# A change to a kernel

A Trainium2 kernel in raw Bass. Each change is traced through the code before it is run; then its result is given, and at the end why.

## The inputs

From the reference program:

~~~python
kernel_name = 'mk_gnn_resnorm_d1_gnn_r64_adf00f'
_drawn_inputs = setup_inputs
def setup_inputs(seed: int=0):
    np.random.seed(seed)
    _w = jnp.asarray
    def _rec_inputs():
        import jax
        import jax.numpy as jnp
        _gk = jax.random.key(seed)
        x = -0.0001006 + 1 * jax.random.normal(jax.random.fold_in(_gk, 1), (100000, 96), jnp.float32)
        src = jax.random.randint(jax.random.fold_in(_gk, 2), (50000,), 0, 100000, jnp.int32)
        dst = jnp.minimum((100000 * jax.random.uniform(jax.random.fold_in(_gk, 3), (50000,)) ** 2.0).astype(jnp.int32), 99999)
        _o = jnp.argsort(dst, stable=True)
        src = src[_o]
        dst = dst[_o]
        edge_attr_32 = 0.000196303 + 1.00016 * jax.random.normal(jax.random.fold_in(_gk, 11), (50000, 32), jnp.float32)
        return (x, src, dst, edge_attr_32)
    x, src, dst, edge_attr_32 = _rec_inputs()
    def _L0_gnn_setup():
        import jax, jax.numpy as jnp
        import numpy as np
        N, E = (50000, 12500)
        DIN = DOUT = 96
        DE = 32
        def _egnn_conv(x, src, dst, edge_attr, W_msg, W_edge, W_root, b):
            msg = x[src] @ W_msg + edge_attr @ W_edge
            agg = jax.ops.segment_max(msg, dst, num_segments=x.shape[0])
            agg = jnp.where(jnp.isneginf(agg), 0.0, agg)
            return agg + x @ W_root + b
        key = jax.random.key(seed)
        ks = jax.random.split(key, 10)
        rn = lambda k, sh, sc: jax.random.normal(k, sh, jnp.float32) * sc
        return {'X': rn(ks[0], (N, DIN), 1.0), 'edge_index': jax.random.randint(ks[1], (2, E), 0, N, jnp.int32), 'edge_attr': rn(ks[2], (E, DE), 1.0), 'W1_msg': rn(ks[3], (DIN, DOUT), DIN ** (-0.5)), 'W1_edge': rn(ks[4], (DE, DOUT), DE ** (-0.5)), 'W1_root': rn(ks[5], (DIN, DOUT), DIN ** (-0.5)), 'b1': jnp.zeros((DOUT,), jnp.float32), 'W2_msg': rn(ks[6], (DOUT, DOUT), DOUT ** (-0.5)), 'W2_edge': rn(ks[7], (DE, DOUT), DE ** (-0.5)), 'W2_root': rn(ks[8], (DOUT, DOUT), DOUT ** (-0.5)), 'b2': jnp.zeros((DOUT,), jnp.float32)}
    _L0_gnn_all = _L0_gnn_setup()
    _L0_gnn_in = {k: v for k, v in _L0_gnn_all.items() if k in ('W1_msg', 'W1_edge', 'W1_root', 'b1', 'W2_msg', 'W2_edge', 'W2_root', 'b2')}
    del _L0_gnn_all
    return {'x': x, 'src': src, 'dst': dst, 'edge_attr_32': edge_attr_32, 'L0_gnn_W1_msg': _L0_gnn_in['W1_msg'], 'L0_gnn_W1_edge': _L0_gnn_in['W1_edge'], 'L0_gnn_W1_root': _L0_gnn_in['W1_root'], 'L0_gnn_b1': _L0_gnn_in['b1'], 'L0_gnn_W2_msg': _L0_gnn_in['W2_msg'], 'L0_gnn_W2_edge': _L0_gnn_in['W2_edge'], 'L0_gnn_W2_root': _L0_gnn_in['W2_root'], 'L0_gnn_b2': _L0_gnn_in['b2']}
def setup_inputs(seed=0):
    import zlib
    import numpy as np
    out = dict(_drawn_inputs(seed))
    spreads = {'L0_gnn_b1': (0.0, 0.1), 'L0_gnn_b2': (0.0, 0.1)}
    factors = {}
    for name, (base, spread) in spreads.items():
        noise = np.random.default_rng([zlib.crc32(name.encode()), seed]).standard_normal(out[name].shape)
        drawn = base * np.exp(spread * noise) if base else spread * noise
        out[name] = jnp.asarray(drawn.astype(out[name].dtype))
    for name, factor in factors.items():
        out[name] = (out[name] * factor).astype(out[name].dtype)
    return out
~~~

## The kernel

This version passes the check below. Parts that the changes do not touch are left out, as marked.

~~~python
from contextlib import ExitStack
import concourse.bass as bass
from concourse import mybir
F32 = mybir.dt.float32
BF16 = mybir.dt.bfloat16
I32 = mybir.dt.int32
ALU = mybir.AluOpType
ACT = mybir.ActivationFunctionType
AX_X = mybir.AxisListType.X
P = 128
GROUP = 4
RI = 16
SB = P * RI
SPARE = 2 * SB
SLOPE = 0.01
EPS = 1e-5
BIG = 3.3895313892515355e38
DMA = 16
LAST = 6
META_STEPS = 21
NORM_STEPS = 3
BACK_STEP = 1
SCAN = GROUP * P
def gnn(nc, x, src, dst, edge_attr, weights, out):
    N, D = x.shape
    E, DE = edge_attr.shape
    K = D + DE
    NSB, E_LEFT = divmod(E, SB)
    NBL, N_LEFT = divmod(N, SB)
    EJ = 8
    EP, NP = E_LEFT // EJ, N_LEFT // RI
    assert K == P and EP * EJ == E_LEFT and NP * RI == N_LEFT and EP <= P and NP <= P
    assert NSB % 2 == 0 and NBL == 2 * NSB and NBL % LAST == 0
    HALF = RI // 2
    NG = RI // GROUP
    EG_LEFT = EJ // GROUP
    SB_USES = (NSB // 2 + 1, NSB // 2)
    EDGE_GROUPS = NSB * NG + EG_LEFT
    BLOCKS = NBL + 1
    MP = 125
    MC = E // MP
    assert MP * MC == E
    with ExitStack() as ctx:
        def sb(name, shape, dt):
            return ctx.enter_context(nc.sbuf_tensor(name, shape, dt))
        def psum(name, shape):
            return ctx.enter_context(nc.psum_tensor(name, shape, F32))
        def sem(name):
            return ctx.enter_context(nc.semaphore(name))
        def sems(name, n=2):
            return [sem(f"{name}{i}") for i in range(n)]
        root = [nc.dram_tensor(f"root{i}", (N + SPARE, D), F32, kind="Internal").ap() for i in range(2)]
        rows_to_dram = nc.dram_tensor("scatter_rows", (E,), I32, kind="Internal").ap()
        keep_dram = nc.dram_tensor("keep_row", (E,), BF16, kind="Internal").ap()
        needs_dram = nc.dram_tensor("needs_table", (BLOCKS, 2), I32, kind="Internal").ap()
# ... lines 56 to 64 left out
        src_now = sb("src_now", [P, 2, RI], I32)
        rows_now = sb("rows_now", [P, 2, RI], I32)
        stats = sb("stats", [P, RI, 6], F32)
        small = sb("small", [P, 2, 6, RI], F32)
        slopes = sb("slopes", [P, 1], F32)
        eps = sb("eps", [P, 1], F32)
        first = sb("first", [P, NSB + 1], I32)
        below = sb("below", [P, 2, NSB + 1], F32)
        share = sb("share", [P, 2, NSB + 1], F32)
        bound_i = sb("bound_i", [P, 1], I32)
        bound = sb("bound", [P, 1], F32)
        needs = sb("needs", [P, 2], I32)
        needs_f = sb("needs_f", [P, 2], F32)
        gathered = [shared[:, i * RI * K:(i + 1) * RI * K].rearrange("p (r k) -> p r k", k=K) for i in range(2)]
# ... lines 79 to 90 left out
        def meta(i, dt):
            a = flat[0:MP, meta_at - (i + 1) * MC:meta_at - i * MC]
            return a if dt is F32 else a.bitcast(dt)
        this_dst, next_dst, prev_dst, number = (meta(i, I32) for i in range(4))
# ... lines 95 to 105 left out
        preset, dst_in, meta_step, meta_out = sem("preset"), sem("dst_in"), sem("meta_step"), sem("meta_out")
        numbered, spare_zeroed = sem("numbered"), sem("spare_zeroed")
# ... lines 108 to 111 left out
        src_staged, rows_in, edges_turned = sems("src_staged"), sems("rows_in"), sems("edges_turned")
        attr_in, attr_placed = sem("attr_in"), sem("attr_placed")
        et_full, et_free, et_scaled = sems("et_full", NG - 1), sems("et_free"), sems("et_scaled")
        em_full, em_free = sem("em_full"), sem("em_free")
        keep_in, scan_part, scanned = sem("keep_in"), sem("scan_part"), sem("scanned")
        eb_full, eb_free = sem("eb_full"), sem("eb_free")
        pool_open = sem("pool_open")
        rows_staged = sems("rows_staged")
        staged, scattered = sems("staged"), [sems("scattered_a"), sems("scattered_b")]
        last_in, leaky_done = sems("last_in", 3), sem("leaky_done")
        y_full, y_free = sems("y_full", NG), [sems("y_free_a", NG), sems("y_free_b", NG)]
        vec_step, var_done, dev_done = sem("vec_step"), sem("var_done"), sem("dev_done")
        inverted, scaled = sem("inverted"), sem("scaled")
        out_stored = sems("out_stored")
        def blocks(a, width):
            return a[0:NBL * SB, :].rearrange("(b p r) d -> b p (r d)", p=P, r=width)
        def rows_left(a):
            return a[NBL * SB:N, :].rearrange("(p r) d -> p (r d)", r=RI)
# ... lines 130 to 138 left out
        dst_row = dst.rearrange("(a e) -> a e", a=1)
        LAYER_ROWS = ((NSB // 2 * RI + EJ) * DMA, NSB // 2 * RI * DMA)
        class Slot:
            def __init__(self, layer, it, odd):
                self.layer, self.odd, self.full = layer, odd, it is not None
                self.s = 2 * it + odd if self.full else NSB
                self.half = it if self.full else NSB // 2
                self.use = layer * SB_USES[odd] + self.half
                self.order = layer * (NSB + 1) + self.s
                self.ep, self.ej = (P, RI) if self.full else (EP, EJ)
                self.egroups = NG if self.full else EG_LEFT
                self.cols = self.ep * self.ej
                self.np = P if self.full else NP
                self.nblocks = 2 if self.full else 1
                self.ngroups = NG * self.nblocks
            def block(self, k):
                return 2 * self.s + k
            def block_use(self, k):
                return self.layer * (NSB + (1 if k == 0 else 0)) + self.s
            def ngroup_use(self, j):
                return self.layer * BLOCKS * (NG // 2) + self.block(j // NG) * (NG // 2) + (j % NG) // 2
            def root_use(self, j):
                return self.layer * BLOCKS + self.block(j // NG)
            def egroup_use(self, q):
                return self.layer * (EDGE_GROUPS // 2) + self.s * (NG // 2) + q // 2
            def egroup(self, q):
                return self.layer * EDGE_GROUPS + self.s * NG + q
            def rows(self):
                return self.layer * LAYER_ROWS[self.odd] + (self.half * RI + self.ej) * DMA
            def nodes_turned(self, j):
                if j % NG == NG - 1:
                    return block_turned[j // NG], self.block_use(j // NG) + 1
                return nt_full[j % NG], self.root_use(j) + 1
            def edges_turned(self, q):
                if q == self.egroups - 1:
                    return edges_turned[self.odd], self.use + 1
                return et_full[q], (self.order if q == 0 else self.layer * NSB + self.s) + 1
            def stages(self):
                if self.layer:
                    return SB_USES[self.odd] + (self.half + 1) * DMA
                return self.half + 1
            def scan_parts(self):
                return self.layer * (NSB * (NG - 1) + EG_LEFT - 1) + self.s * (NG - 1)
        def slots(body, eng, layer):
            for odd in range(2):
                body(Slot(layer, 0, odd))
            with eng.Fori(1, NSB // 2) as it:
                for odd in range(2):
                    body(Slot(layer, it, odd))
            body(Slot(layer, None, 0))
        def staggered(body, eng, layer):
            body(None, Slot(layer, 0, 0), None)
            body(Slot(layer, 0, 0), Slot(layer, 0, 1), None)
            body(Slot(layer, 0, 1), Slot(layer, 1, 0), Slot(layer, 0, 0))
            with eng.Fori(1, NSB // 2 - 1) as it:
                body(Slot(layer, it, 0), Slot(layer, it, 1), Slot(layer, it - 1, 1))
                body(Slot(layer, it, 1), Slot(layer, it + 1, 0), Slot(layer, it, 0))
            end = NSB // 2 - 1
            body(Slot(layer, end, 0), Slot(layer, end, 1), Slot(layer, end - 1, 1))
            body(Slot(layer, end, 1), Slot(layer, None, 0), Slot(layer, end, 0))
            body(Slot(layer, None, 0), None, Slot(layer, end, 1))
            body(None, None, Slot(layer, None, 0))
        def counts(t, n, back):
            groups = t.egroups if t else 0, n.ngroups if n else 0, back.egroups if back else 0
            return *groups, max(groups[0] + 1, groups[1] + 1, (BACK_STEP if t else 0) + groups[2])
        def stage(eng, t, copy):
            if isinstance(t.s, int) and t.s == 0:
                eng.wait_ge(block_turned[0], (t.layer + 1) * (NSB + 1))
                eng.wait_ge(block_turned[1], (t.layer + 1) * NSB)
            eng.wait_ge(eb_free, t.egroup(t.egroups))
            eng.wait_ge(scattered[t.layer][t.odd], t.half * RI * DMA)
            tiles = bass.ds(t.s * RI, t.ej)
            to, of = nodes_in[0:t.ep, t.odd, 0:t.ej * D], hold[0:t.ep, tiles, :].rearrange("p r d -> p (r d)")
            copy(to, of).then_inc(staged[t.odd], DMA if t.layer else 1)
        def root_to_sbuf(eng, t, j):
            bank, half = j % 2, (j % NG) // 2
            eng.wait_ge(no_full[bank], t.ngroup_use(j) + 1)
            if j % 2 == 0:
                eng.wait_ge(root_stored[half], DMA * t.root_use(j))
            at = slice((j % 2) * GROUP * D, (j % 2 + 1) * GROUP * D)
            to, of = root_out[0:t.np, half, at], no_ps[bank][0:t.np, 0:GROUP * D]
            return lambda copy: copy(to, of).then_inc(no_free[bank], 1)
        class Last:
            def __init__(self, it, k):
                it, k = it + k // LAST, k % LAST
                self.b = LAST * it + k
                self.use2, self.use3 = it * (LAST // 2) + k // 2, it * (LAST // 3) + k // 3
                self.k2, self.k3 = k % 2, k % 3
                self.full = not (isinstance(self.b, int) and self.b == NBL)
                self.n = P if self.full else NP
                self.there = not (isinstance(self.b, int) and self.b >= BLOCKS)
        def last_phase(eng, body):
            for k in range(LAST):
                body(0, k)
            with eng.Fori(1, NBL // LAST - 1) as it:
                for k in range(LAST):
                    body(it, k)
            for k in range(LAST + 1):
                body(NBL // LAST - 1, k)
        block = ctx.enter_context(nc.Block())
        @block.sync
        def _(sp):
            sp.dma_start(src_all[:, 0:NSB * RI].rearrange("p (s r) -> p s r", r=RI), src_full).then_inc(src_in, DMA)
            sp.wait_ge(preset, 1)
            sp.dma_start(src_all[0:EP, NSB * RI:NSB * RI + EJ], src_left).then_inc(src_in, DMA)
            for layer in range(2):
                w_msg, w_e, w_r, bias = weights[4 * layer:4 * layer + 4]
# ... lines 246 to 248 left out
                sp.dma_start(w_root[D:D + 1, layer, :], bias.rearrange("(a d) -> a d", a=1)).then_inc(weights_in, DMA)
            sp.dma_start(this_dst, dst.rearrange("(p c) -> p c", c=MC)).then_inc(dst_in, DMA)
            sp.wait_ge(preset, 3)
            last = (MP - 1) * MC
            sp.dma_start(next_dst[0:MP - 1, :], dst[1:last + 1].rearrange("(p c) -> p c", c=MC)).then_inc(dst_in, DMA)
            sp.dma_start(next_dst[MP - 1:MP, 0:MC - 1], dst_row[:, last + 1:E]).then_inc(dst_in, DMA)
            sp.dma_start(prev_dst[0:1, 1:MC], dst_row[:, 0:MC - 1]).then_inc(dst_in, DMA)
            sp.dma_start(prev_dst[1:MP, :], dst[MC - 1:E - 1].rearrange("(p c) -> p c", c=MC)).then_inc(dst_in, DMA)
            with nc.allow_non_contiguous_dma(reason="the first dst of each superblock"):
                sp.dma_start(first[0:BLOCKS, :], dst_row[:, 0:E:SB].to_broadcast([BLOCKS, NSB + 1])).then_inc(dst_in, DMA)
            sp.wait_ge(zeroed, 1)
            for layer in range(2):
                for i in range(SPARE // SB):
                    to = root[layer][N + i * SB:N + (i + 1) * SB, :].rearrange("(p r) d -> p (r d)", r=RI)
                    sp.dma_start(to, zero_rows).then_inc(spare_zeroed, DMA)
            sp.wait_ge(meta_step, META_STEPS)
            sp.dma_start(rows_to_dram.rearrange("(p c) -> p c", c=MC), target).then_inc(meta_out, DMA)
            sp.dma_start(keep_dram.rearrange("(p c) -> p c", c=MC), keep_all).then_inc(meta_out, DMA)
            sp.dma_start(needs_dram, needs[0:BLOCKS, :]).then_inc(meta_out, DMA)
            def loads(t):
                h = h_of[t.layer]
                for k in range(t.nblocks):
# ... lines 271 to 275 left out
                    if k == 0:
                        sp.wait_ge(attr_placed, t.order)
                        if t.full:
                            sp.dma_start(attr[:], attr_full[t.s]).then_inc(attr_in, DMA)
                        else:
                            sp.dma_start(attr[0:EP, 0:EJ * DE], attr_left).then_inc(attr_in, DMA)
            def load_rows(t):
                if t.layer:
                    stage(sp, t, sp.dma_start)
                sp.wait_ge(scattered[t.layer][t.odd], t.half * RI * DMA)
                if t.full:
                    sp.dma_start(rows_now[:, t.odd, :], to_full[t.s]).then_inc(rows_staged[t.odd], DMA)
                else:
                    sp.dma_start(rows_now[0:EP, t.odd, 0:EJ], to_left).then_inc(rows_staged[t.odd], DMA)
            for layer in range(2):
                slots(loads, sp, layer)
                slots(load_rows, sp, layer)
                if layer == 0:
                    for odd in range(2):
                        sp.wait_ge(scattered[0][odd], LAYER_ROWS[odd])
        @block.gpsimd
        def _(pool):
            nc.gpsimd.memset(ident[:], 0.0).then_inc(numbered, 1)
            pool.wait_ge(numbered, 1)
            nc.gpsimd.affine_select(out=ident[:], in_=ident[:], compare_op=ALU.not_equal, fill=1.0, base=0,
                                    pattern=[[-1, P]], channel_multiplier=1).then_inc(ident_done, 1)
            nc.gpsimd.iota(number, pattern=[[1, MC]], base=0, channel_multiplier=MC).then_inc(numbered, 1)
            nc.gpsimd.iota(bound_i[:], pattern=[[0, 1]], base=SB, channel_multiplier=SB).then_inc(numbered, 1)
            def gather(t):
                pool.wait_ge(src_staged[t.odd], t.layer * SB_USES[0] + t.half + 1)
                pool.wait_ge(edges_turned[t.odd], t.use)
                pool.sem_inc(pool_open, 1)
                for i in range(t.ej):
                    nc.gpsimd.indirect_dma_start(
                        out=gathered[t.odd][0:t.ep, i, 0:D], out_offset=None, in_=h_of[t.layer],
                        in_offset=bass.IndirectOffsetOnAxis(ap=src_now[0:t.ep, t.odd, i:i + 1], axis=0),
                    ).then_inc(rows_in[t.odd], DMA)
            def scatter(t):
                pool.wait_ge(staged[t.odd], t.stages())
                pool.wait_ge(rows_staged[t.odd], DMA * (t.use + 1))
                pool.sem_inc(pool_open, 1)
                for i in range(t.ej):
                    nc.gpsimd.indirect_dma_start(
                        out=root[t.layer],
                        out_offset=bass.IndirectOffsetOnAxis(ap=rows_now[0:t.ep, t.odd, i:i + 1], axis=0),
                        in_=nodes_in[0:t.ep, t.odd, i * D:(i + 1) * D], in_offset=None, compute_op=ALU.add,
                    ).then_inc(scattered[t.layer][t.odd], DMA)
            for layer in range(2):
                slots(gather, pool, layer)
                pool.wait_ge(spare_zeroed, 2 * (SPARE // SB) * DMA)
                for half in range(2):
                    pool.wait_ge(root_stored[half], (layer + 1) * BLOCKS * DMA)
                slots(scatter, pool, layer)
                for odd in range(2):
                    pool.wait_ge(scattered[layer][odd], LAYER_ROWS[odd])
        @block.tensor
        def _(pe):
            pe.wait_ge(ident_done, 1)
            pe.wait_ge(weights_in, 8 * DMA)
            pe.wait_ge(zeroed, 2)
            def turn_nodes(t, j):
                k, g, bank = j // NG, j % NG, j % 2
                if g == 0:
                    pe.wait_ge(block_in[k], DMA * (t.block_use(k) + 1))
                pe.wait_ge(nt_free[bank], t.ngroup_use(j))
                for i in range(GROUP):
                    at = (g * GROUP + i) * D
                    last = nc.tensor.transpose(nt_ps[bank][0:D, i * t.np:(i + 1) * t.np],
                                               nodes_in[0:t.np, k, at:at + D], ident[0:t.np, 0:t.np])
                last.then_inc(t.nodes_turned(j)[0], 1)
            def root_of(t, j):
                bank = j % 2
                pe.wait_ge(nt_free[bank], t.ngroup_use(j) + 1)
                pe.wait_ge(no_free[bank], t.ngroup_use(j))
                for i in range(GROUP):
                    last = nc.tensor.matmul(no_ps[bank][0:t.np, i * D:(i + 1) * D],
                                            nodes_t[0:D + 1, bank, i * t.np:(i + 1) * t.np],
                                            w_root[0:D + 1, t.layer, :], start=True, stop=True)
                last.then_inc(no_full[bank], 1)
            def turn_edges(t, q):
                bank = q % 2
                if q == 0:
                    pe.wait_ge(rows_in[t.odd], t.rows())
                    pe.wait_ge(attr_placed, t.order + 1)
                pe.wait_ge(et_free[bank], t.egroup_use(q))
                for i in range(GROUP):
                    last = nc.tensor.transpose(et_ps[bank][:, i * t.ep:(i + 1) * t.ep],
                                               gathered[t.odd][0:t.ep, q * GROUP + i, :], ident[0:t.ep, 0:t.ep])
                last.then_inc(t.edges_turned(q)[0], 1)
            def messages(t, q):
                bank = q % 2
                pe.wait_ge(et_free[bank], t.egroup_use(q) + 1)
                pe.wait_ge(em_free, t.egroup(q))
                ins = nc.tensor.matmul(em_ps[0:D, 0:GROUP * t.ep], w_edge[:, t.layer, :],
                                       edges_t[:, 0:GROUP * t.ep], start=True, stop=True)
                ins.then_inc(em_full, 1)
            def turn_back(t, q):
                pe.wait_ge(scanned, t.order + 1)
                pe.wait_ge(eb_free, t.egroup(q))
                for i in range(GROUP):
                    cols = msgs[t.odd][0:D, q * GROUP + i:t.cols:t.ej]
                    last = nc.tensor.transpose(eb_ps[0:t.ep, i * D:(i + 1) * D], cols, ident[0:D, 0:D])
                last.then_inc(eb_full, 1)
            def slot(t, n, back):
                egroups, ngroups, bgroups, steps = counts(t, n, back)
# ... lines 381 to 391 left out
                        turn_back(back, j - first_back)
            for layer in range(2):
                staggered(slot, pe, layer)
            pe.wait_ge(eb_free, 2 * EDGE_GROUPS)
            def add(it, k):
                t = Last(it, k)
                pe.wait_ge(leaky_done, t.b + 1)
                for g in range(NG):
                    pe.wait_ge(y_free[t.k2][g], t.use2)
                    cols = slice(g * GROUP * D, (g + 1) * GROUP * D)
                    y = y_ps[t.k2][g][0:t.n, 0:GROUP * D]
                    nc.tensor.matmul(y, ident[0:t.n, 0:t.n], last_x[t.k3][0:t.n, cols], start=True, stop=False)
                    nc.tensor.matmul(y, ident[0:t.n, 0:t.n], last_root[t.k3][0:t.n, cols], start=False,
                                     stop=True).then_inc(y_full[g], 1)
            last_phase(pe, add)
        @block.scalar
        def _(act):
            act.wait_ge(meta_out, 3 * DMA)
            def read_nodes(t, j):
                bank = j % 2
                act.wait_ge(*t.nodes_turned(j))
                act.wait_ge(no_full[bank], t.ngroup_use(j))
                cols = slice(0, GROUP * t.np)
                nc.scalar.activation(nodes_t[0:D, bank, cols], nt_ps[bank][0:D, cols], ACT.Copy,
                                     scale=SLOPE if t.layer else 1.0,
                                     ).then_inc((nt_scaled if t.layer else nt_free)[bank], 1)
            def read_edges(t, q):
                bank = q % 2
                act.wait_ge(*t.edges_turned(q))
                act.wait_ge(em_full, t.egroup(q))
                cols = slice(0, GROUP * t.ep)
                nc.scalar.activation(edges_t[:, cols], et_ps[bank][:, cols], ACT.Copy,
                                     scale=slopes[:, 0:1] if t.layer else 1.0,
                                     ).then_inc((et_scaled if t.layer else et_free)[bank], 1)
            def read_messages(t, q):
                act.wait_ge(em_full, t.egroup(q) + 1)
                if q == 0:
                    act.wait_ge(scanned, t.order)
                    view = keep_full[t.s] if t.full else keep_left
                    act.dma_start(keep[0:D, 0:t.cols], view.to_broadcast([D, t.cols])).then_inc(keep_in, DMA)
                to = msgs[t.odd][0:D, 0:t.cols].rearrange("d (p r) -> d p r", r=t.ej)[:, :, q * GROUP:(q + 1) * GROUP]
                nc.scalar.activation(to, em_ps[0:D, 0:GROUP * t.ep].rearrange("d (i p) -> d p i", i=GROUP),
                                     ACT.Copy).then_inc(em_free, 1)
            def read_root(t, j):
                root_to_sbuf(act, t, j)(nc.scalar.copy)
            def store_root(t, j):
                half = (j % NG) // 2
                act.wait_ge(no_free[0], t.ngroup_use(j - 1) + 1)
                act.wait_ge(no_free[1], t.ngroup_use(j) + 1)
                view = root[t.layer]
                at = slice(half * HALF * D, (half + 1) * HALF * D)
                if t.full:
                    to = blocks(view, RI)[t.block(j // NG)][:, at]
                else:
                    to = rows_left(view)[:, at]
                act.dma_start(to, root_out[0:t.np, half, :]).then_inc(root_stored[half], DMA)
            def slot(t, n, back):
                egroups, ngroups, bgroups, steps = counts(t, n, back)
# ... lines 450 to 460 left out
                            store_root(n, j - 2)
                    if t and j == 1:
                        store_root(t, t.ngroups - 1)
            for layer in range(2):
                staggered(slot, act, layer)
                if layer == 0:
                    slots(lambda t: stage(act, t, nc.scalar.copy), act, layer)
            act.wait_ge(eb_full, 2 * EDGE_GROUPS)
            def load(t, before=None):
                need = [act.value_load(needs_dram[bass.ds(t.b, 1), odd:odd + 1], min_val=1, max_val=LAYER_ROWS[odd])
                        for odd in range(2)]
                if before:
                    act.wait_ge(y_full[NG - 1], before.b + 1)
                for odd in range(2):
                    act.wait_ge(scattered[1][odd], need[odd])
                x_at = blocks(x, RI)[t.b] if t.full else rows_left(x)
                root_at = blocks(root[1], RI)[t.b] if t.full else rows_left(root[1])
                act.dma_start(last_root[t.k3][0:t.n, :], root_at).then_inc(last_in[t.k3], DMA)
                act.dma_start(last_x[t.k3][0:t.n, :], x_at).then_inc(last_in[t.k3], DMA)
            def deviation(t):
                act.wait_ge(var_done, t.b + 1)
                nc.scalar.activation(small[0:t.n, t.k2, 3, :], small[0:t.n, t.k2, 2, :], ACT.Sqrt,
                                     bias=eps[0:t.n, 0:1]).then_inc(dev_done, 1)
            def normalise(t, g):
                for i in range(GROUP):
                    r = g * GROUP + i
                    last = nc.scalar.activation(
                        last_out[t.k2][0:t.n, r * D:(r + 1) * D], y_ps[t.k2][g][0:t.n, i * D:(i + 1) * D],
                        ACT.Identity, bias=small[0:t.n, t.k2, 5, r:r + 1], scale=small[0:t.n, t.k2, 4, r:r + 1])
                last.then_inc(y_free[t.k2][g], 1)
            def finish(it, k):
                t, following, ahead = Last(it, k), Last(it, k + 1), Last(it, k + 4)
                act.wait_ge(scaled, t.b + 1)
                act.wait_ge(out_stored[t.k2], DMA * t.use2)
                for g in range(NG):
                    if g == NG - 1 and following.there:
                        deviation(following)
                    normalise(t, g)
                    if g == 0 and ahead.there:
                        load(ahead, following)
                act.wait_ge(y_free[t.k2][NG - 1], t.use2 + 1)
                out_at = blocks(out, RI)[t.b] if t.full else rows_left(out)
                act.dma_start(out_at, last_out[t.k2][0:t.n, :]).then_inc(out_stored[t.k2], DMA)
            for k in range(3):
                load(Last(0, k))
# ... lines 506 to 508 left out
            for k2 in range(2):
                act.wait_ge(out_stored[k2], DMA * ((BLOCKS + 1 - k2) // 2))
        @block.vector
        def _(dve):
# ... lines 513 to 519 left out
            nc.vector.memset(slopes[D:K, :], 1.0)
            nc.vector.memset(msgs[1][0:D, SB - 1:SB], -BIG).then_inc(zeroed, 1)
            def stage_src(s, odd, before):
                dve.wait_ge(rows_in[odd], before)
                nc.vector.tensor_copy(src_now[:, odd, :], src_all[:, bass.ds(s * RI, RI)]).then_inc(src_staged[odd], 1)
            def link(ins):
                link.n += 1
                ins.then_inc(meta_step, 1)
                dve.wait_ge(meta_step, link.n)
            link.n = 0
            def metadata():
                dve.wait_ge(dst_in, 6 * DMA)
                dve.wait_ge(numbered, 3)
                link(nc.vector.tensor_tensor(same_next, this_dst, next_dst, ALU.is_equal))
                link(nc.vector.tensor_scalar(number, number, SPARE - 1, None, ALU.bitwise_and))
                link(nc.vector.tensor_scalar(spare, number, float(N), None, ALU.add))
                link(nc.vector.tensor_tensor(step, spare, this_dst, ALU.subtract))
                link(nc.vector.tensor_tensor(step, step, same_next, ALU.mult))
                link(nc.vector.tensor_tensor(target, step, this_dst, ALU.add))
                link(nc.vector.tensor_tensor(same_prev, this_dst, prev_dst, ALU.is_equal))
                link(nc.vector.tensor_scalar(same_prev, same_prev, -0.5, 2.0, ALU.add, ALU.mult))
                link(nc.vector.tensor_scalar(keep_all, same_prev, BIG, None, ALU.mult))
                link(nc.vector.tensor_copy(bound[:], bound_i[:]))
                link(nc.vector.memset(share[:], 0.0))
                link(nc.vector.memset(share[:, 0, 0:NSB:2], float(RI * DMA)))
                link(nc.vector.memset(share[:, 1, 1:NSB:2], float(RI * DMA)))
                link(nc.vector.memset(share[:, 0, NSB:NSB + 1], float(EJ * DMA)))
                for odd in range(2):
                    link(nc.vector.tensor_scalar(below[0:BLOCKS, odd, :], first[0:BLOCKS, :], bound[0:BLOCKS, 0:1],
                                                 None, ALU.is_lt))
                    link(nc.vector.tensor_tensor(below[0:BLOCKS, odd, :], below[0:BLOCKS, odd, :],
                                                 share[0:BLOCKS, odd, :], ALU.mult))
                    link(nc.vector.tensor_reduce(needs_f[0:BLOCKS, odd:odd + 1], below[0:BLOCKS, odd, :], AX_X, ALU.add))
                link(nc.vector.tensor_scalar(needs[0:BLOCKS, :], needs_f[0:BLOCKS, :], 1.0, None, ALU.max))
                assert link.n == META_STEPS
            def place_attr(t):
                dve.wait_ge(attr_in, DMA * (t.order + 1))
                dve.wait_ge(edges_turned[t.odd], t.use)
                nc.vector.tensor_copy(gathered[t.odd][0:t.ep, 0:t.ej, D:K],
                                      attr[0:t.ep, 0:t.ej * DE].rearrange("p (r k) -> p r k", k=DE),
                                      ).then_inc(attr_placed, 1)
            def leaky_nodes(t, j):
                bank, cols = j % 2, slice(0, GROUP * t.np)
                dve.wait_ge(nt_scaled[bank], t.ngroup_use(j) - BLOCKS * (NG // 2) + 1)
                nc.vector.tensor_tensor(nodes_t[0:D, bank, cols], nt_ps[bank][0:D, cols], nodes_t[0:D, bank, cols],
                                        ALU.max).then_inc(nt_free[bank], 1)
            def leaky_edges(t, q):
                bank, cols = q % 2, slice(0, GROUP * t.ep)
                dve.wait_ge(et_scaled[bank], t.egroup_use(q) - EDGE_GROUPS // 2 + 1)
                nc.vector.tensor_tensor(edges_t[:, cols], et_ps[bank][:, cols], edges_t[:, cols],
                                        ALU.max).then_inc(et_free[bank], 1)
            def read_root(t, j):
                root_to_sbuf(dve, t, j)(nc.vector.tensor_copy)
# ... lines 573 to 585 left out
            def read_back(t, q):
                dve.wait_ge(eb_full, t.egroup(q) + 1)
                if t.full:
                    to = hold[:, bass.ds(t.s * RI + q * GROUP, GROUP), :]
                else:
                    to = hold[0:EP, NSB * RI + q * GROUP:NSB * RI + (q + 1) * GROUP, :]
                nc.vector.tensor_copy(to, eb_ps[0:t.ep, 0:GROUP * D].rearrange("p (r d) -> p r d", d=D)).then_inc(eb_free, 1)
            def slot(t, n, back):
# ... lines 594 to 598 left out
                for j in range(max(steps, egroups + 1 + scans)):
# ... lines 600 to 612 left out
                    if 0 <= j - egroups - 1 < scans:
                        scan(t, j - egroups - 1)
            dve.wait_ge(src_in, 2 * DMA)
            for layer in range(2):
                if layer == 0:
                    stage_src(0, 0, 0)
                    stage_src(1, 1, 0)
                    metadata()
                    dve.wait_ge(meta_out, 3 * DMA)
                    dve.wait_ge(spare_zeroed, 2 * (SPARE // SB) * DMA)
                else:
                    stage_src(0, 0, LAYER_ROWS[0])
                    stage_src(1, 1, LAYER_ROWS[1])
                staggered(slot, dve, layer)
            def leaky(t):
                dve.wait_ge(last_in[t.k3], 2 * DMA * (t.use3 + 1))
                r = last_root[t.k3][0:t.n, :]
                nc.vector.scalar_tensor_tensor(r, r, SLOPE, r, ALU.mult, ALU.max).then_inc(leaky_done, 1)
            def moments(it, k):
                t, ahead = Last(it, k), Last(it, k + 2)
                mean, diff, var, dev, inv, shift = (small[0:t.n, t.k2, i, :] for i in range(6))
                def step_done(ins, i):
                    ins.then_inc(vec_step, 1)
                    dve.wait_ge(vec_step, t.b * NORM_STEPS + i + 1)
                for g in range(NG):
                    dve.wait_ge(y_full[g], t.b + 1)
                    for i in range(GROUP):
                        last = nc.vector.bn_stats(stats[0:t.n, g * GROUP + i, :],
                                                  y_ps[t.k2][g][0:t.n, i * D:(i + 1) * D])
                step_done(last, 0)
                even, odd = stats[0:t.n, :, 1], stats[0:t.n, :, 4]
                if not (isinstance(t.b, int) and t.b < 2):
                    dve.wait_ge(y_free[t.k2][NG - 1], t.use2)
                nc.vector.tensor_tensor(diff, even, odd, ALU.subtract)
                nc.vector.tensor_tensor(mean, even, odd, ALU.add)
                step_done(nc.vector.tensor_tensor(var, stats[0:t.n, :, 2], stats[0:t.n, :, 5], ALU.add), 1)
                step_done(nc.vector.scalar_tensor_tensor(diff, diff, 0.25, diff, ALU.mult, ALU.mult), 2)
                nc.vector.scalar_tensor_tensor(var, var, 1.0 / D, diff, ALU.mult, ALU.add).then_inc(var_done, 1)
                if ahead.there:
                    leaky(ahead)
                dve.wait_ge(dev_done, t.b + 1)
                nc.vector.reciprocal(inv, dev).then_inc(inverted, 1)
                dve.wait_ge(inverted, t.b + 1)
                nc.vector.scalar_tensor_tensor(shift, mean, -0.5, inv, ALU.mult, ALU.mult).then_inc(scaled, 1)
            dve.wait_ge(eb_free, 2 * EDGE_GROUPS)
            leaky(Last(0, 0))
            leaky(Last(0, 1))
            last_phase(dve, moments)
_WEIGHTS = [f"L0_gnn_{w}" for w in ("W1_msg", "W1_edge", "W1_root", "b1", "W2_msg", "W2_edge", "W2_root", "b2")]
_INS = ["x", "src", "dst", "edge_attr_32"] + _WEIGHTS
def kernel(**inputs):
# ... lines 664 to 669 left out
    for name in _INS:
        a = _np.ascontiguousarray(inputs[name])
        arrays[f"in_{name}_dram"] = a
        args.append(nc.dram_tensor(f"in_{name}_dram", a.shape, _mybir.dt.from_np(a.dtype), kind="ExternalInput").ap())
    shape = inputs["x"].shape
    out = nc.dram_tensor("out_0_dram", tuple(shape), _mybir.dt.float32, kind="ExternalOutput").ap()
# ... lines 676 to 679 left out
~~~

## The check

Each version is built for the chip and then run in the instruction-level simulator with its race detector on. The run must end, and the outputs must be finite and agree with the reference within bounds. A version can fail by a data race, a semaphore race, a deadlock, NaN or inf, wrong values, a read of memory that it has not written, or a refusal by the build. The simulator fills memory that was never written with NaN and refuses most reads of bytes that still belong to an earlier tile. The race detector takes semaphore waits and drains, with what follows from them, as order. Queue order serves between TensorE's matmuls and transposes, except in the row-tile case below; on another engine it does not order a compute instruction's write after an earlier compute instruction's read, whatever the distance. It also counts as data races, when nothing orders them, two engines on one PSUM bank and 32-partition quadrant, reads included; two matmuls from different row tiles of one tiling mode into one bank and quadrant; and two Pool instructions in which different Q7 cores both read or both write the same 16 partitions, the cores being counted from each operand's start partition. A wait on an engine's compute instruction covers its earlier compute instructions. Most reads of SBUF or PSUM bytes last written under another tensor's name are refused, padding included.

## Change 1, to the kernel above

~~~diff
--- before.py
+++ after.py
@@ -17,7 +17,7 @@
 BIG = 3.3895313892515355e38
 DMA = 16
 LAST = 6
-META_STEPS = 21
+META_STEPS = 22
 NORM_STEPS = 3
 BACK_STEP = 1
 SCAN = GROUP * P
@@ -68,8 +68,8 @@
         small = sb("small", [P, 2, 6, RI], F32)
         slopes = sb("slopes", [P, 1], F32)
         eps = sb("eps", [P, 1], F32)
-        first = sb("first", [P, NSB + 1], I32)
-        below = sb("below", [P, 2, NSB + 1], F32)
+        ends = sb("ends", [P, NSB + 1], I32)
+        reach = sb("reach", [P, 2, NSB + 1], F32)
         share = sb("share", [P, 2, NSB + 1], F32)
         bound_i = sb("bound_i", [P, 1], I32)
         bound = sb("bound", [P, 1], F32)
@@ -173,10 +173,6 @@
                 if q == self.egroups - 1:
                     return edges_turned[self.odd], self.use + 1
                 return et_full[q], (self.order if q == 0 else self.layer * NSB + self.s) + 1
-            def stages(self):
-                if self.layer:
-                    return SB_USES[self.odd] + (self.half + 1) * DMA
-                return self.half + 1
             def scan_parts(self):
                 return self.layer * (NSB * (NG - 1) + EG_LEFT - 1) + self.s * (NG - 1)
         def slots(body, eng, layer):
@@ -186,6 +182,27 @@
                 for odd in range(2):
                     body(Slot(layer, it, odd))
             body(Slot(layer, None, 0))
+        class Turn:
+            def __init__(self, layer, it, odd):
+                self.layer, self.half, self.odd = layer, it, odd
+                number = 2 * it + odd
+                self.first = isinstance(number, int) and number == 0
+                self.full = not (isinstance(number, int) and number == (0 if layer else NSB))
+                self.s = NSB - number if layer else number
+                self.use = layer * SB_USES[odd] + it
+                self.ep, self.ej = (P, RI) if self.full else (EP, EJ)
+                self.before = 0 if isinstance(it, int) and it == 0 else it * RI * DMA
+                if layer and not odd and not self.first:
+                    self.before = self.before - (RI - EJ) * DMA
+                self.held = EDGE_GROUPS * (layer + 1) if layer or not self.full else (self.s + 1) * NG
+                self.staged = SB_USES[odd] + (it + 1) * DMA if layer else it + 1
+        def turns(body, eng, layer):
+            for odd in range(2):
+                body(Turn(layer, 0, odd))
+            with eng.Fori(1, NSB // 2) as it:
+                for odd in range(2):
+                    body(Turn(layer, it, odd))
+            body(Turn(layer, NSB // 2, 0))
         def staggered(body, eng, layer):
             body(None, Slot(layer, 0, 0), None)
             body(Slot(layer, 0, 0), Slot(layer, 0, 1), None)
@@ -202,11 +219,11 @@
             groups = t.egroups if t else 0, n.ngroups if n else 0, back.egroups if back else 0
             return *groups, max(groups[0] + 1, groups[1] + 1, (BACK_STEP if t else 0) + groups[2])
         def stage(eng, t, copy):
-            if isinstance(t.s, int) and t.s == 0:
+            if t.first:
                 eng.wait_ge(block_turned[0], (t.layer + 1) * (NSB + 1))
                 eng.wait_ge(block_turned[1], (t.layer + 1) * NSB)
-            eng.wait_ge(eb_free, t.egroup(t.egroups))
-            eng.wait_ge(scattered[t.layer][t.odd], t.half * RI * DMA)
+            eng.wait_ge(scattered[t.layer][t.odd], t.before)
+            eng.wait_ge(eb_free, t.held)
             tiles = bass.ds(t.s * RI, t.ej)
             to, of = nodes_in[0:t.ep, t.odd, 0:t.ej * D], hold[0:t.ep, tiles, :].rearrange("p r d -> p (r d)")
             copy(to, of).then_inc(staged[t.odd], DMA if t.layer else 1)
@@ -221,12 +238,13 @@
         class Last:
             def __init__(self, it, k):
                 it, k = it + k // LAST, k % LAST
-                self.b = LAST * it + k
+                self.c = LAST * it + k
+                self.b = NBL - self.c
                 self.use2, self.use3 = it * (LAST // 2) + k // 2, it * (LAST // 3) + k // 3
                 self.k2, self.k3 = k % 2, k % 3
-                self.full = not (isinstance(self.b, int) and self.b == NBL)
+                self.full = not (isinstance(self.c, int) and self.c == 0)
                 self.n = P if self.full else NP
-                self.there = not (isinstance(self.b, int) and self.b >= BLOCKS)
+                self.there = not (isinstance(self.c, int) and self.c >= BLOCKS)
         def last_phase(eng, body):
             for k in range(LAST):
                 body(0, k)
@@ -254,8 +272,9 @@
             sp.dma_start(next_dst[MP - 1:MP, 0:MC - 1], dst_row[:, last + 1:E]).then_inc(dst_in, DMA)
             sp.dma_start(prev_dst[0:1, 1:MC], dst_row[:, 0:MC - 1]).then_inc(dst_in, DMA)
             sp.dma_start(prev_dst[1:MP, :], dst[MC - 1:E - 1].rearrange("(p c) -> p c", c=MC)).then_inc(dst_in, DMA)
-            with nc.allow_non_contiguous_dma(reason="the first dst of each superblock"):
-                sp.dma_start(first[0:BLOCKS, :], dst_row[:, 0:E:SB].to_broadcast([BLOCKS, NSB + 1])).then_inc(dst_in, DMA)
+            with nc.allow_non_contiguous_dma(reason="the last dst of each superblock"):
+                sp.dma_start(ends[0:BLOCKS, 0:NSB],
+                             dst_row[:, SB - 1:E:SB].to_broadcast([BLOCKS, NSB])).then_inc(dst_in, DMA)
             sp.wait_ge(zeroed, 1)
             for layer in range(2):
                 for i in range(SPARE // SB):
@@ -282,14 +301,15 @@
             def load_rows(t):
                 if t.layer:
                     stage(sp, t, sp.dma_start)
-                sp.wait_ge(scattered[t.layer][t.odd], t.half * RI * DMA)
+                else:
+                    sp.wait_ge(scattered[t.layer][t.odd], t.before)
                 if t.full:
                     sp.dma_start(rows_now[:, t.odd, :], to_full[t.s]).then_inc(rows_staged[t.odd], DMA)
                 else:
                     sp.dma_start(rows_now[0:EP, t.odd, 0:EJ], to_left).then_inc(rows_staged[t.odd], DMA)
             for layer in range(2):
                 slots(loads, sp, layer)
-                slots(load_rows, sp, layer)
+                turns(load_rows, sp, layer)
                 if layer == 0:
                     for odd in range(2):
                         sp.wait_ge(scattered[0][odd], LAYER_ROWS[odd])
@@ -300,7 +320,7 @@
             nc.gpsimd.affine_select(out=ident[:], in_=ident[:], compare_op=ALU.not_equal, fill=1.0, base=0,
                                     pattern=[[-1, P]], channel_multiplier=1).then_inc(ident_done, 1)
             nc.gpsimd.iota(number, pattern=[[1, MC]], base=0, channel_multiplier=MC).then_inc(numbered, 1)
-            nc.gpsimd.iota(bound_i[:], pattern=[[0, 1]], base=SB, channel_multiplier=SB).then_inc(numbered, 1)
+            nc.gpsimd.iota(bound_i[:], pattern=[[0, 1]], base=NBL * SB, channel_multiplier=-SB).then_inc(numbered, 1)
             def gather(t):
                 pool.wait_ge(src_staged[t.odd], t.layer * SB_USES[0] + t.half + 1)
                 pool.wait_ge(edges_turned[t.odd], t.use)
@@ -311,7 +331,7 @@
                         in_offset=bass.IndirectOffsetOnAxis(ap=src_now[0:t.ep, t.odd, i:i + 1], axis=0),
                     ).then_inc(rows_in[t.odd], DMA)
             def scatter(t):
-                pool.wait_ge(staged[t.odd], t.stages())
+                pool.wait_ge(staged[t.odd], t.staged)
                 pool.wait_ge(rows_staged[t.odd], DMA * (t.use + 1))
                 pool.sem_inc(pool_open, 1)
                 for i in range(t.ej):
@@ -325,7 +345,7 @@
                 pool.wait_ge(spare_zeroed, 2 * (SPARE // SB) * DMA)
                 for half in range(2):
                     pool.wait_ge(root_stored[half], (layer + 1) * BLOCKS * DMA)
-                slots(scatter, pool, layer)
+                turns(scatter, pool, layer)
                 for odd in range(2):
                     pool.wait_ge(scattered[layer][odd], LAYER_ROWS[odd])
         @block.tensor
@@ -395,7 +415,7 @@
             pe.wait_ge(eb_free, 2 * EDGE_GROUPS)
             def add(it, k):
                 t = Last(it, k)
-                pe.wait_ge(leaky_done, t.b + 1)
+                pe.wait_ge(leaky_done, t.c + 1)
                 for g in range(NG):
                     pe.wait_ge(y_free[t.k2][g], t.use2)
                     cols = slice(g * GROUP * D, (g + 1) * GROUP * D)
@@ -464,13 +484,13 @@
             for layer in range(2):
                 staggered(slot, act, layer)
                 if layer == 0:
-                    slots(lambda t: stage(act, t, nc.scalar.copy), act, layer)
+                    turns(lambda t: stage(act, t, nc.scalar.copy), act, layer)
             act.wait_ge(eb_full, 2 * EDGE_GROUPS)
             def load(t, before=None):
-                need = [act.value_load(needs_dram[bass.ds(t.b, 1), odd:odd + 1], min_val=1, max_val=LAYER_ROWS[odd])
+                need = [act.value_load(needs_dram[bass.ds(t.c, 1), odd:odd + 1], min_val=1, max_val=LAYER_ROWS[odd])
                         for odd in range(2)]
                 if before:
-                    act.wait_ge(y_full[NG - 1], before.b + 1)
+                    act.wait_ge(y_full[NG - 1], before.c + 1)
                 for odd in range(2):
                     act.wait_ge(scattered[1][odd], need[odd])
                 x_at = blocks(x, RI)[t.b] if t.full else rows_left(x)
@@ -478,7 +498,7 @@
                 act.dma_start(last_root[t.k3][0:t.n, :], root_at).then_inc(last_in[t.k3], DMA)
                 act.dma_start(last_x[t.k3][0:t.n, :], x_at).then_inc(last_in[t.k3], DMA)
             def deviation(t):
-                act.wait_ge(var_done, t.b + 1)
+                act.wait_ge(var_done, t.c + 1)
                 nc.scalar.activation(small[0:t.n, t.k2, 3, :], small[0:t.n, t.k2, 2, :], ACT.Sqrt,
                                      bias=eps[0:t.n, 0:1]).then_inc(dev_done, 1)
             def normalise(t, g):
@@ -490,7 +510,7 @@
                 last.then_inc(y_free[t.k2][g], 1)
             def finish(it, k):
                 t, following, ahead = Last(it, k), Last(it, k + 1), Last(it, k + 4)
-                act.wait_ge(scaled, t.b + 1)
+                act.wait_ge(scaled, t.c + 1)
                 act.wait_ge(out_stored[t.k2], DMA * t.use2)
                 for g in range(NG):
                     if g == NG - 1 and following.there:
@@ -539,17 +559,18 @@
                 link(nc.vector.tensor_tensor(same_prev, this_dst, prev_dst, ALU.is_equal))
                 link(nc.vector.tensor_scalar(same_prev, same_prev, -0.5, 2.0, ALU.add, ALU.mult))
                 link(nc.vector.tensor_scalar(keep_all, same_prev, BIG, None, ALU.mult))
+                link(nc.vector.memset(ends[:, NSB:], N))
                 link(nc.vector.tensor_copy(bound[:], bound_i[:]))
                 link(nc.vector.memset(share[:], 0.0))
                 link(nc.vector.memset(share[:, 0, 0:NSB:2], float(RI * DMA)))
                 link(nc.vector.memset(share[:, 1, 1:NSB:2], float(RI * DMA)))
                 link(nc.vector.memset(share[:, 0, NSB:NSB + 1], float(EJ * DMA)))
                 for odd in range(2):
-                    link(nc.vector.tensor_scalar(below[0:BLOCKS, odd, :], first[0:BLOCKS, :], bound[0:BLOCKS, 0:1],
-                                                 None, ALU.is_lt))
-                    link(nc.vector.tensor_tensor(below[0:BLOCKS, odd, :], below[0:BLOCKS, odd, :],
+                    link(nc.vector.tensor_scalar(reach[0:BLOCKS, odd, :], ends[0:BLOCKS, :], bound[0:BLOCKS, 0:1],
+                                                 None, ALU.is_ge))
+                    link(nc.vector.tensor_tensor(reach[0:BLOCKS, odd, :], reach[0:BLOCKS, odd, :],
                                                  share[0:BLOCKS, odd, :], ALU.mult))
-                    link(nc.vector.tensor_reduce(needs_f[0:BLOCKS, odd:odd + 1], below[0:BLOCKS, odd, :], AX_X, ALU.add))
+                    link(nc.vector.tensor_reduce(needs_f[0:BLOCKS, odd:odd + 1], reach[0:BLOCKS, odd, :], AX_X, ALU.add))
                 link(nc.vector.tensor_scalar(needs[0:BLOCKS, :], needs_f[0:BLOCKS, :], 1.0, None, ALU.max))
                 assert link.n == META_STEPS
             def place_attr(t):
@@ -633,15 +654,15 @@
                 mean, diff, var, dev, inv, shift = (small[0:t.n, t.k2, i, :] for i in range(6))
                 def step_done(ins, i):
                     ins.then_inc(vec_step, 1)
-                    dve.wait_ge(vec_step, t.b * NORM_STEPS + i + 1)
+                    dve.wait_ge(vec_step, t.c * NORM_STEPS + i + 1)
                 for g in range(NG):
-                    dve.wait_ge(y_full[g], t.b + 1)
+                    dve.wait_ge(y_full[g], t.c + 1)
                     for i in range(GROUP):
                         last = nc.vector.bn_stats(stats[0:t.n, g * GROUP + i, :],
                                                   y_ps[t.k2][g][0:t.n, i * D:(i + 1) * D])
                 step_done(last, 0)
                 even, odd = stats[0:t.n, :, 1], stats[0:t.n, :, 4]
-                if not (isinstance(t.b, int) and t.b < 2):
+                if not (isinstance(t.c, int) and t.c < 2):
                     dve.wait_ge(y_free[t.k2][NG - 1], t.use2)
                 nc.vector.tensor_tensor(diff, even, odd, ALU.subtract)
                 nc.vector.tensor_tensor(mean, even, odd, ALU.add)
@@ -650,9 +671,9 @@
                 nc.vector.scalar_tensor_tensor(var, var, 1.0 / D, diff, ALU.mult, ALU.add).then_inc(var_done, 1)
                 if ahead.there:
                     leaky(ahead)
-                dve.wait_ge(dev_done, t.b + 1)
+                dve.wait_ge(dev_done, t.c + 1)
                 nc.vector.reciprocal(inv, dev).then_inc(inverted, 1)
-                dve.wait_ge(inverted, t.b + 1)
+                dve.wait_ge(inverted, t.c + 1)
                 nc.vector.scalar_tensor_tensor(shift, mean, -0.5, inv, ALU.mult, ALU.mult).then_inc(scaled, 1)
             dve.wait_ge(eb_free, 2 * EDGE_GROUPS)
             leaky(Last(0, 0))
~~~

### Trace

1. Hunks, in order.
- `META_STEPS` goes from 21 to 22.
- `first`/`below` become `ends`/`reach`, with the same shapes.
- `Slot.stages` is removed. `Turn`/`turns` are added, and layer 1 walks superblocks from the last to the first.
- `stage` uses `t.first`, `t.before` and `t.held`.
- `Last` gains a counter `c`, and `b = NBL - c`.
- The DMA of first dsts becomes one of last dsts into `ends[0:BLOCKS, 0:NSB]`.
- `load_rows` waits through `stage` in layer 1. SP, Pool and Act use `turns`.
- `bound_i` descends from `NBL * SB`.
- Last-phase waits use `c`. `needs_dram` is indexed by `c`.
- Metadata gains a memset of `ends[:, NSB:]`, and the compare becomes `is_ge`.

2. Constants. N=100000 gives NBL=48 and NP=106. E=50000 gives NSB=24 and EP=106. NG=4, EDGE_GROUPS=98, BLOCKS=49, SB_USES=(13,12), and LAYER_ROWS=(3200,3072).

3. Does the link count match 22? Links through `keep_all` are 9. The new memset makes 10, `bound` 11, and four `share` memsets 15. Two rounds of three make 21 and `needs` 22. SP's `meta_step` wait uses the same constant. Closed.

4. Is `ends` fully written under its name? `SB - 1:E:SB` gives 2047 through 49151, which is 24 columns. The memset fills column 24 on all partitions with 100000. `dst_in` still receives six DMAs, and `dve.wait_ge(dst_in, 6 * DMA)` precedes the memset. `link` waits before the compare. Both shapes are [49, 25]. Closed.

5. `bound_i` is 98304 on partition 0 and 0 on partition 48, with negative values beyond that are never used. Numbers below 2^24 stay exact in fp32 compares. Block b=48-c needs each superblock whose last dst is at least b·2048. Because dst is sorted, that is a suffix, and layer 1 scatters the suffix first. Edges that do not end a run go to spare rows from N upward, outside the blocks. The chosen sets are right.

6. `Turn`, layer 0. Number 0 has s=0 and held 4. A middle turn, it=5 and odd=1, has s=11, before=5·256=1280 and held=48. The last turn has s=24, ep=106, ej=8, before=3072 and held=98. `staged` is it+1. These equal the former Slot values.

7. `Turn`, layer 1. Number 0 has s=24, not full, before=0, held=196 and staged threshold 13+16=29. Number 1 has s=23, before=0 and staged 12+16=28. Number 2 has s=22 and before=256-128=128, exactly the left superblock's eight DMAs. The middle turn it=5, odd 0 has before=1152=128+4·256. The last turn, it=12, has s=0 and before=2944=128+11·256. `use` ends at 25, so `rows_staged` threshold 416 equals 26 DMAs. Closed.

8. Can reversed staging overwrite something live? In layer 1, `stage` waits for all 196 `eb_free`, so all of `hold` is final. The first turn also waits `block_turned` at 50 and 48, and SP issues later DMAs only after these. `nodes_in` and `rows_now` are refilled only after `t.before` on that parity. Spare rows repeat every 4096 edges, that is every second superblock: s=24 and s=22 share rows and parity, so the same wait orders them. Closed.

9. `Last`. c=0 gives b=48 with 106 partitions. c=1 gives b=47, full. The Fori middle it=4, k=2 gives c=26, b=22. The final body gives c=48, b=0. `ahead` reaches c=48 at it=7, k=2 and is absent beyond that. The semaphore thresholds count c. The y banks start each group with `start=True`, so a short first block leaves nothing for the next one to accumulate. Closed.

10. What aliases the last-phase buffers is left out, and the bodies of `slot` and `scan` are left out partly. Nothing is concluded from them.

11. Are the waits in `load` exact totals? For odd 0 the needs are 128+256k, and for odd 1 they are 256k, which match the completed turns of step 7. The exception is a zero, which `tensor_scalar(needs..., 1.0, None, ALU.max)` turns into 1. Can a zero occur?

12. Row c=0 has bound 98304. Dst is 100000·u², sorted, with 50000 draws. The fraction with dst at least 98304 is 1-√0.98304, about 0.0085, or about 426 edges. The left superblock alone holds 848. Edge 49151, the last of s=23, has u near 0.983 and dst near 96630, with a spread of about 110. It lies far under 98304. So every full superblock misses: `needs[0]` is 128 for odd 0 and max(0,1)=1 for odd 1.

13. In the version before, block 0 had bound 2048, and about 7150 edges lie below it. Both parities had a superblock starting under it, so the floor of 1 was never the value used. The new order makes it the value.

14. What meets `act.wait_ge(scattered[1][1], 1)`? Turn 1 (s=23) issues 16 indirect DMAs, each with `.then_inc(scattered[t.layer][t.odd], DMA)`, and no wait stands between them. Before them the semaphore is 0. The first of the sixteen to complete satisfies 1. The Trainium skill's DMA page says DMAs on one queue are not ordered in completion, and that an intermediate count does not tell which bytes have landed. So any of the 16 increments can meet the wait.

15. Could Act already be ordered after all sixteen? Its preceding wait is `scattered[1][0]` at 128, which covers the eight DMAs of s=24 only. `eb_full` at 196 comes earlier still. Pool issues turn 1 after turn 0 without Act's help. Nothing orders the sixteen before the wait.

16. Does the early release corrupt data? The s=23 scatter writes rows under 98304 and spare rows, while the load reads 98304 to 99999. The values stay right and no bytes overlap. It does not deadlock either, since turn 1 always comes. The fault is only in the semaphore.

17. For c=1 the bound is 96256. Edge 49151 near 96630 most likely reaches it, giving 256, a complete turn. Only c=0 has the ambiguous wait.

18. Ranking. Arithmetic, order and data appear sound. The one defect is the threshold 1 on `scattered[1][1]` for the first block loaded, which sixteen unordered increments can each satisfy, on every schedule. The forecast is a semaphore race; the doubt is whether the detector treats a threshold below the first increment as ambiguous.

Verdict before the run: it fails with a semaphore race (chance of passing: 35 in 100).

### Result

The version failed with a semaphore race.

~~~text
SemaphoreRace: Activation (I-5022) waits for semaphore $157 scattered_b1 >= 1, which can be met by Pool (I-1108) (incremented it to 16) and also by Pool (I-1144) (incremented it to 208): on hardware the wait may pass after either.
~~~

## Trying a fix

Steps 11 to 15 found this. `scattered_b1 >= 1` is the floored zero of `needs` for c=0; increments to 16 and to 208 both belong to the sixteen unordered DMAs of s=23. The repair must give a full 256 there while leaving odd 0 at 128, so a larger common floor is unsuitable.

~~~diff
--- before.py
+++ after.py
@@ -560,5 +560,5 @@
                 link(nc.vector.tensor_scalar(same_prev, same_prev, -0.5, 2.0, ALU.add, ALU.mult))
                 link(nc.vector.tensor_scalar(keep_all, same_prev, BIG, None, ALU.mult))
-                link(nc.vector.memset(ends[:, NSB:], N))
+                link(nc.vector.memset(ends[:, NSB - 1:], N))
                 link(nc.vector.tensor_copy(bound[:], bound_i[:]))
                 link(nc.vector.memset(share[:], 0.0))
~~~

Superblock 23 now counts for every block, so odd 1 starts at 256, a completed turn; turn 3 waits for 256 before it adds more. Odd 0 keeps 128. The memset follows all six `dst_in` DMAs, and 22 links remain. Scattering does not depend on the last phase, so no deadlock arises. The remaining risk is a later fault that the first message hid, such as buffer aliasing in left-out lines. Chance of passing: 85 in 100.

The patched version passed the check.

The run confirms that a threshold of a whole turn removes the race and shows no second fault; the patched version was not run on a chip. The patch makes the wait unambiguous by ordering more than the data need: block 48, which needs nothing from superblock 23, now waits for all of it. The try says that the repair must give 256, but that was one choice: another whole-turn total on this semaphore, such as 512, would be as unambiguous. The floor in `1.0, None, ALU.max` stays but has no effect, since the needs are at least 128 and 256.

## Why change 1 failed

The deciding rule is a settled point about semaphores: among equal DMA increments like these, one that a wait does not count is safe only if it is ordered after the wait or after the increments that the wait counted. Within a turn neither holds; at a turn's end the `t.before` wait supplies the second. Before the change, block 0's bound lay above the first dst of superblocks 0 and 1, so both parities needed whole turns.

Only the checker objects. A need of zero means that superblock 23 writes only rows below 98304 or spare rows from 100000, while the load reads 98304 to 99999. That follows from the code; no chip run shows it.

The trace in hindsight. The forecast of a semaphore race was right, and steps 11 to 15 decided it. Step 16's reading of the data as safe also stands, though no run tests it. The first result settles the doubt in step 18: the checker does treat a threshold below the first increment as ambiguous where several unordered increments can meet it. Step 10 rightly drew nothing from left-out lines. The patched version passed with only the last column's memset widened, which bears out the arithmetic of steps 11 and 12.

To carry over. When a change alters which work a computed semaphore threshold counts, evaluate the threshold for every block on the actual data. At each value, among equal DMA increments like these, every one that the wait does not count should be ordered after the wait or after the increments that it counts. A floor of 1 that was never used before can become a wait that any of several unordered DMA increments meets.
